# A change to a kernel

A Trainium2 kernel in Tile for eight cores. Each change is traced through the code before it is run; then its result is given, and at the end why.

## The inputs

From the reference program:

~~~python
kernel_name = 'mk_adj_resnorm_d2_adj_r2_4a912c'
~~~

The reference program's inputs, by name, type and shape, before any split over the cores:

~~~text
x: bfloat16 [5120, 64]
adj: bfloat16 [5120, 5120]
L0_gnn_W_u: bfloat16 [64, 64]
L0_gnn_diag_u: bfloat16 [2048]
L0_gnn_par_u: bfloat16 [2]
L0_gnn_W_i: bfloat16 [64, 64]
L0_gnn_diag_i: bfloat16 [3072]
L0_gnn_par_i: bfloat16 [2]
L0_gnn_ln_gamma: bfloat16 [64]
L0_gnn_ln_beta: bfloat16 [64]
L1_gnn_t: bfloat16 [1]
L1_gnn_B: bfloat16 [64, 64]
L1_gnn_W1: bfloat16 [65, 128]
L1_gnn_b1: bfloat16 [128]
L1_gnn_W2: bfloat16 [128, 64]
L1_gnn_b2: bfloat16 [64]
~~~

## The kernel

This version passes the check below.

~~~python
import concourse.bass as bass
import concourse.tile as tile
from concourse import mybir
from concourse.masks import make_identity
BF = mybir.dt.bfloat16
F32 = mybir.dt.float32
ALU = mybir.AluOpType
ACT = mybir.ActivationFunctionType
AX = mybir.AxisListType
N = 5120
D = 64
NC = 8
R = N // NC
P = 128
K = R // P
CB = R // P
T = N // P
NU = 2048
TU = NU // P
E1 = D + 1
PIECES = ((0,), (1, 2), (3, 4))
TAIL = ((0, 1, 2), (3, 4))
LEAD = 11
CHUNKS = (2, 3, 5, 5, 5, 5, 5, 5, 3, 2)
GATE = 3
def input_shard_spec():
    return {
        "adj": (None, ("core_a", "core_b", "hbm")),
        "x": (("core_a", "core_b", "hbm"), None),
    }
def kernel(tc, ins, outs):
    nc = tc.nc
    out = outs[0]
    x, adj = ins["x"], ins["adj"]
    groups = [list(range(NC))]
    with (
        tc.sbuf_pool(name="big", bufs=1) as big,
        tc.sbuf_pool(name="cst", bufs=1) as cst,
        tc.sbuf_pool(name="wk", bufs=1) as wk,
    ):
        nc.scalar.preload_act_table(ACT.Sqrt)
        xo = cst.tile([P, K, D], BF, name="xo")
        nc.sync.dma_start(out=xo[:], in_=x[:, :].rearrange("(k p) f -> p k f", p=P))
        w_sb = cst.tile([D, 2, D], BF, name="w_sb")
        dgr = cst.tile([T, P], BF, name="dgr")
        par = cst.tile([D, 2, 2], BF, name="par")
        nc.sync.dma_start(out=w_sb[:, 0, :], in_=ins["L0_gnn_W_u"][:, :])
        nc.sync.dma_start(out=w_sb[:, 1, :], in_=ins["L0_gnn_W_i"][:, :])
        nc.scalar.dma_start(out=dgr[0:TU, :], in_=ins["L0_gnn_diag_u"][:].rearrange("(t p) -> t p", p=P))
        nc.scalar.dma_start(out=dgr[TU:T, :], in_=ins["L0_gnn_diag_i"][:].rearrange("(t p) -> t p", p=P))
        nc.gpsimd.dma_start(out=par[:, 0, :], in_=ins["L0_gnn_par_u"][:].unsqueeze(0).broadcast_to([D, 2]))
        nc.gpsimd.dma_start(out=par[:, 1, :], in_=ins["L0_gnn_par_i"][:].unsqueeze(0).broadcast_to([D, 2]))
        a_sb = big.tile([P, T, R], BF, name="a_sb")
        a_view = adj[:, :].rearrange("(t p) c -> p t c", p=P)
        first = [sum(CHUNKS[:i]) for i in range(len(CHUNKS))]
        def load_a(i):
            nc.sync.dma_start(out=a_sb[:, first[i]:first[i] + CHUNKS[i], :], in_=a_view[:, first[i]:first[i] + CHUNKS[i], :])
        for i in range(GATE):
            load_a(i)
        ident = cst.tile([P, P], BF, name="ident")
        make_identity(nc, ident[:])
        eps = cst.tile([P, 1], F32, name="eps")
        nc.vector.memset(eps[:], 1e-5)
        pid_v = nc.vector.partition_id()
        pid_t = nc.tensor.partition_id()
        e_own = cst.tile([P, K, D], BF, name="e_own")
        e_sb = cst.tile([P, NC, K * D], BF, name="e_sb")
        at = big.tile([P, CB, T, P], BF, name="at")
        z_sb = cst.tile([P, CB, E1], BF, name="z_sb")
        nc.vector.memset(z_sb[:, :, D:E1], 1.0)
        bT = cst.tile([D, D], BF, name="bT")
        hb = cst.tile([P, 1], F32, name="hb")
        with (
            tc.psum_pool(name="pse", bufs=1) as pse,
            tc.psum_pool(name="psz", bufs=1) as psz,
            tc.psum_pool(name="pst", bufs=4) as pst,
        ):
            psx = pse.tile([P, 1024], BF, name="psx")
            xT = cst.tile([D, K, P], BF, name="xT")
            for k in range(K):
                nc.tensor.transpose(psx[0:D, k * P:(k + 1) * P], xo[:, k, :], ident[:])
            nc.scalar.copy(xT[:].rearrange("f k p -> f (k p)"), psx[0:D, 0:R])
            nc.tensor.transpose(psx[:, R:R + T], dgr[:, :], ident[0:T, 0:T])
            ws = cst.tile([D, 2], F32, name="ws")
            nc.vector.tensor_reduce(ws[:], w_sb[:], axis=AX.X, op=ALU.add)
            wm = cst.tile([D, 2, D], F32, name="wm")
            nc.vector.scalar_tensor_tensor(wm[:], ws[:].unsqueeze(2).broadcast_to([D, 2, D]), -1.0 / D, w_sb[:],
                                           op0=ALU.mult, op1=ALU.add)
            cpar = cst.tile([D, 2], F32, name="cpar")
            nc.vector.tensor_tensor(cpar[:], par[:, :, 0], par[:, :, 1], op=ALU.mult)
            w3 = cst.tile([D, 4 * D], BF, name="w3")
            for j, s in enumerate((0, 1, 1, 1)):
                nc.vector.tensor_scalar(w3[:, j * D:(j + 1) * D], wm[:, s, :], cpar[:, s:s + 1], None, op0=ALU.mult)
            pw = pse.tile([P, 512], F32, name="pw")
            for k in range(K):
                side = (pid_t * K + k) >> 4
                nc.tensor.matmul(pw[:, k * D:(k + 1) * D], lhsT=xT[:, k, :], rhs=w3[:, bass.ds(side * D, D)],
                                 start=True, stop=True)
            xs = cst.tile([P, K], F32, name="xs")
            nc.vector.tensor_reduce(xs[:], xo[:], axis=AX.X, op=ALU.add)
            xc = cst.tile([P, K, D], F32, name="xc")
            nc.vector.scalar_tensor_tensor(xc[:], xs[:].unsqueeze(2).broadcast_to([P, K, D]), -1.0 / D, xo[:],
                                           op0=ALU.mult, op1=ALU.add)
            dgc = cst.tile([P, K], F32, name="dgc")
            nc.vector.tensor_copy(dgc[:], psx[:, R:R + T][:, bass.ds(pid_v * K, K)])
            for k in range(K):
                nc.vector.scalar_tensor_tensor(e_own[:, k, :], pw[:, k * D:(k + 1) * D], dgc[:, k:k + 1], xc[:, k, :],
                                               op0=ALU.mult, op1=ALU.add)
            nc.vector.tensor_copy(a_sb[:, first[GATE], 0:1], e_own[:, K - 1, 0:1])
            with tc.collective(replica_groups=groups, shared_outs=[e_sb[:]], sems=1) as cc:
                (recv,) = cc.sems
                inc = cc.remote_dma_broadcast_einops(e_sb[:], e_own[:].rearrange("p k f -> p (k f)"), remote_sem=recv,
                                                     repeat="R p f -> S p R f")
                cc.wait_inc(recv, inc, acquire=[e_sb[:]])
            for i in range(GATE, len(CHUNKS)):
                load_a(i)
            vecs = cst.tile([P, 3, D], BF, name="vecs")
            for j, nm in enumerate(("L0_gnn_ln_gamma", "L0_gnn_ln_beta", "L1_gnn_b2")):
                nc.sync.dma_start(out=vecs[:, j, :], in_=ins[nm][:].unsqueeze(0).broadcast_to([P, D]))
            b_sb = cst.tile([D, D], BF, name="b_sb")
            nc.sync.dma_start(out=b_sb[:], in_=ins["L1_gnn_B"][:, :])
            w1 = cst.tile([D, P], BF, name="w1")
            nc.sync.dma_start(out=w1[:], in_=ins["L1_gnn_W1"][0:D, :])
            w1b = cst.tile([2, P], BF, name="w1b")
            nc.sync.dma_start(out=w1b[0:1, :], in_=ins["L1_gnn_W1"][D:D + 1, :])
            nc.sync.dma_start(out=w1b[1:2, :], in_=ins["L1_gnn_b1"][:].unsqueeze(0))
            tb = cst.tile([2, 1], BF, name="tb")
            nc.vector.memset(tb[:], 1.0)
            nc.sync.dma_start(out=tb[0:1, :], in_=ins["L1_gnn_t"][:].unsqueeze(0))
            w2 = cst.tile([P, D], BF, name="w2")
            nc.sync.dma_start(out=w2[:], in_=ins["L1_gnn_W2"][:, :])
            zp = psz.tile([P, CB, D], F32, name="zp")
            def transpose_tile(t):
                pt = pst.tile([P, CB, P], BF, name="pt")
                for c in range(CB):
                    nc.tensor.transpose(pt[:, c, :], a_sb[:, t, c * P:(c + 1) * P], ident[:])
                if t % 5 < 3:
                    nc.vector.tensor_copy(at[:, :, t, :], pt[:])
                else:
                    nc.scalar.copy(at[:, :, t, :], pt[:])
            def z_tile(t):
                for c in range(CB):
                    nc.tensor.matmul(zp[:, c, :], lhsT=a_sb[:, t, c * P:(c + 1) * P],
                                     rhs=e_sb[:, t // K, (t % K) * D:(t % K + 1) * D],
                                     start=(t == 0 and c == 0), stop=(t == T - 1), skip_group_check=True)
            done = 0
            for t in range(T):
                transpose_tile(t)
                while done < t + 1 and done < 2 * (t - LEAD):
                    z_tile(done)
                    done += 1
            while done < T:
                z_tile(done)
                done += 1
            nc.vector.tensor_copy(z_sb[:, 0:2, 0:D], zp[:, 0:2, :])
            nc.scalar.copy(z_sb[:, 2:CB, 0:D], zp[:, 2:CB, :])
            nc.tensor.transpose(psx[0:D, 0:D], b_sb[:], ident[0:D, 0:D])
            nc.vector.tensor_copy(bT[:], psx[0:D, 0:D])
            nc.tensor.matmul(pw[:, 0:1], lhsT=w1b[:], rhs=tb[:], start=True, stop=True)
            nc.vector.tensor_copy(hb[:], pw[:, 0:1])
        def bc(v, n):
            return v.unsqueeze(1).broadcast_to([P, n, D])
        res2 = wk.tile([P, K, D], F32, name="res2")
        nc.vector.scalar_tensor_tensor(res2[:], xo[:], 2.0, bc(vecs[:, 1, :], K), op0=ALU.mult, op1=ALU.add)
        hp = [wk.tile([P, NC, len(ks) * E1], BF, name=f"hp{i}") for i, ks in enumerate(PIECES)]
        hr = [wk.tile([P, NC, len(ks) * E1], BF, name=f"hr{i}") for i, ks in enumerate(PIECES)]
        gp = [wk.tile([P, NC, len(ks) * D], BF, name=f"gp{i}") for i, ks in enumerate(TAIL)]
        gr = [wk.tile([P, NC, len(ks) * D], BF, name=f"gr{i}") for i, ks in enumerate(TAIL)]
        fin = [wk.tile([P, NC, len(ks) * D], BF, name=f"fin{i}") for i, ks in enumerate(TAIL)]
        x1 = wk.tile([P, K, D], BF, name="x1")
        x1T = wk.tile([D, K, P], BF, name="x1T")
        xb = wk.tile([P, K, D], BF, name="xb")
        deg = wk.tile([P, K], F32, name="deg")
        y = wk.tile([P, K, D], F32, name="y")
        st = wk.tile([P, K, 6], F32, name="st")
        mv = wk.tile([P, 3, K, 2], F32, name="mv")
        sd = wk.tile([P, 3, K], F32, name="sd")
        rs = wk.tile([P, 3, K], F32, name="rs")
        sq = wk.tile([P, K, D], F32, name="sq")
        hg = wk.tile([P, K, D], F32, name="hg")
        base = wk.tile([P, K, D], BF, name="base")
        x1p = wk.tile([P, K, D], F32, name="x1p")
        hT = wk.tile([P, K, P], BF, name="hT")
        x2 = wk.tile([P, K, D], BF, name="x2")
        def rstd(j, lo, hi, var, scale):
            nc.scalar.activation(sd[:, j, lo:hi], var, ACT.Sqrt, bias=eps[:], scale=scale)
            nc.vector.reciprocal(rs[:, j, lo:hi], sd[:, j, lo:hi])
        def stats(j, k, src):
            nc.vector.bn_stats(out=st[:, k, :], in_=src)
            nc.vector.bn_aggr(out=mv[:, j, k, :], in_=st[:, k, :])
        with tc.psum_pool(name="msc", bufs=3) as msc:
            with tc.psum_pool(name="psh", bufs=4) as psh, \
                    tc.collective(replica_groups=groups, shared_outs=[h[:] for h in hr], sems=len(PIECES)) as cc:
                incs = []
                flip = True
                for i, ks in enumerate(PIECES):
                    n = len(ks)
                    step = min(512 // (n * E1), NC // 2)
                    for d0 in range(0, NC, step):
                        d1 = min(d0 + step, NC)
                        ph = psh.tile([P, 512], F32, name="ph")
                        for d in range(d0, d1):
                            for j, k in enumerate(ks):
                                o = ((d - d0) * n + j) * E1
                                for c in range(CB):
                                    nc.tensor.matmul(ph[:, o:o + E1], lhsT=at[:, c, d * K + k, :], rhs=z_sb[:, c, :],
                                                     start=(c == 0), stop=(c == CB - 1))
                        dst = hp[i][:, d0:d1, :].rearrange("p d f -> p (d f)")
                        if flip:
                            nc.vector.tensor_copy(dst, ph[:, 0:(d1 - d0) * n * E1])
                        else:
                            nc.scalar.copy(dst, ph[:, 0:(d1 - d0) * n * E1])
                        flip = not flip
                    incs.append(cc.remote_dma_broadcast_einops(hr[i][:], hp[i][:], remote_sem=cc.sems[i],
                                                               rearrange="R P S F -> S P R F"))
                for i in range(len(PIECES)):
                    cc.wait_inc(cc.sems[i], incs[i], acquire=[hr[i][:]])
            def hsum(i):
                n = len(PIECES[i])
                m = msc.tile([P, 512], F32, name="m")
                for r in range(NC):
                    nc.tensor.matmul(m[:, 0:n * E1], lhsT=ident[:], rhs=hr[i][:, r, :], start=(r == 0), stop=(r == NC - 1))
                return m[:, 0:n * E1].rearrange("p (k f) -> p k f", f=E1)
            def norms(i, hs):
                ks = PIECES[i]
                lo, hi = ks[0], ks[-1] + 1
                for j, k in enumerate(ks):
                    nc.scalar.activation(sq[:, k, :], hs[:, j, 0:D], ACT.Square, accum_out=mv[:, 0, k, 0:1])
                nc.vector.tensor_tensor(hg[:, lo:hi, :], hs[:, :, 0:D], bc(vecs[:, 0, :], hi - lo), op=ALU.mult)
                nc.vector.tensor_scalar(deg[:, lo:hi], hs[:, :, D], -1.0, None, op0=ALU.mult)
                rstd(0, lo, hi, mv[:, 0, lo:hi, 0], 1.0 / D)
                for k in ks:
                    nc.vector.scalar_tensor_tensor(y[:, k, :], hg[:, k, :], rs[:, 0, k:k + 1], res2[:, k, :],
                                                   op0=ALU.mult, op1=ALU.add)
                for k in ks:
                    stats(1, k, y[:, k, :])
                rstd(1, lo, hi, mv[:, 1, lo:hi, 1], 1.0)
                for k in ks:
                    nc.vector.tensor_scalar(x1[:, k, :], y[:, k, :], mv[:, 1, k, 0:1], rs[:, 1, k:k + 1],
                                            op0=ALU.subtract, op1=ALU.mult)
                nc.gpsimd.tensor_tensor(x1p[:, lo:hi, :], x1[:, lo:hi, :], bc(vecs[:, 2, :], hi - lo), op=ALU.add)
            def project(i):
                ks = PIECES[i]
                n, lo, hi = len(ks), ks[0], ks[-1] + 1
                m = msc.tile([P, 512], F32, name="m")
                pT = m[0:D, 256:256 + n * P // 2].bitcast(BF)
                for j, k in enumerate(ks):
                    nc.tensor.transpose(pT[:, j * P:(j + 1) * P], x1[:, k, :], ident[:])
                nc.vector.tensor_copy(x1T[:, lo:hi, :].rearrange("f k p -> f (k p)"), pT)
                for j, k in enumerate(ks):
                    nc.tensor.matmul(m[:, j * D:(j + 1) * D], lhsT=x1T[:, k, :], rhs=bT[:], start=True, stop=True)
                nc.scalar.copy(xb[:, lo:hi, :].rearrange("p k f -> p (k f)"), m[:, 0:n * D])
                for j, k in enumerate(ks):
                    nc.vector.scalar_tensor_tensor(x1p[:, k, :], m[:, j * D:(j + 1) * D], deg[:, k:k + 1], x1p[:, k, :],
                                                   op0=ALU.mult, op1=ALU.add)
            with tc.psum_pool(name="psg", bufs=1) as psg:
                acc = [psg.tile([P, NC, D], F32, name=f"acc{k}") for k in range(K)]
                def spread(k, cs):
                    for c in cs:
                        for d in range(NC):
                            nc.tensor.matmul(acc[k][:, d, :], lhsT=at[:, c, d * K + k, :], rhs=xb[:, c, :],
                                             start=(c == 0 and d == 0), stop=(c == CB - 1), skip_group_check=True)
                for i, ks in enumerate(PIECES):
                    norms(i, hsum(i))
                    project(i)
                    if i < len(PIECES) - 1:
                        for c in ks:
                            for k in range(K):
                                spread(k, (c,))
                with tc.collective(replica_groups=groups, shared_outs=[g[:] for g in gr], sems=2) as cc:
                    incs = []
                    for i, ks in enumerate(TAIL):
                        for j, k in enumerate(ks):
                            spread(k, PIECES[-1])
                            dst = gp[i][:].rearrange("p d (k f) -> p d k f", f=D)[:, :, j, :]
                            h = NC // 2
                            nc.vector.tensor_copy(dst[:, 0:h], acc[k][:, 0:h, :])
                            nc.scalar.copy(dst[:, h:], acc[k][:, h:, :])
                        incs.append(cc.remote_dma_broadcast_einops(gr[i][:], gp[i][:], remote_sem=cc.sems[i],
                                                                   rearrange="R P S F -> S P R F"))
                    for i in range(2):
                        cc.wait_inc(cc.sems[i], incs[i], acquire=[gr[i][:]])
                for lo, hi in ((0, 3), (3, 5)):
                    m = msc.tile([P, 512], F32, name="m")
                    w = (hi - lo) * P
                    nc.tensor.matmul(m[:, 0:w], lhsT=w1[:], rhs=x1T[:, lo:hi, :].rearrange("f k p -> f (k p)"),
                                     start=True, stop=True)
                    nc.scalar.activation(hT[:, lo:hi, :].rearrange("h k p -> h (k p)"), m[:, 0:w], ACT.Tanh, bias=hb[:])
                nc.scalar.preload_act_table(ACT.Sqrt)
                m = msc.tile([P, 512], F32, name="m")
                for k in range(K):
                    nc.tensor.matmul(m[:, k * D:(k + 1) * D], lhsT=hT[:, k, :], rhs=w2[:], start=True, stop=True)
                nc.vector.tensor_tensor(base[:].rearrange("p k f -> p (k f)"), m[:, 0:K * D],
                                        x1p[:].rearrange("p k f -> p (k f)"), op=ALU.add)
                with tc.collective(replica_groups=groups, shared_outs=[f[:] for f in fin], sems=2) as cc:
                    incs = []
                    for i, ks in enumerate(TAIL):
                        n, lo, hi = len(ks), ks[0], ks[-1] + 1
                        m = msc.tile([P, 512], F32, name="m")
                        nc.tensor.matmul(m[:, 0:n * D], lhsT=ident[:], rhs=base[:, lo:hi, :].rearrange("p k f -> p (k f)"),
                                         start=True, stop=False)
                        for r in range(NC):
                            nc.tensor.matmul(m[:, 0:n * D], lhsT=ident[:], rhs=gr[i][:, r, :],
                                             start=False, stop=(r == NC - 1))
                        for j, k in enumerate(ks):
                            stats(2, k, m[:, j * D:(j + 1) * D])
                        rstd(2, lo, hi, mv[:, 2, lo:hi, 1], 1.0)
                        for j, k in enumerate(ks):
                            nc.vector.tensor_scalar(x2[:, k, :], m[:, j * D:(j + 1) * D], mv[:, 2, k, 0:1],
                                                    rs[:, 2, k:k + 1], op0=ALU.subtract, op1=ALU.mult)
                        incs.append(cc.remote_dma_broadcast_einops(
                            fin[i][:], x2[:, lo:hi, :].rearrange("p k f -> p (k f)"), remote_sem=cc.sems[i],
                            repeat="R p f -> S p R f"))
                    for i in range(2):
                        cc.wait_inc(cc.sems[i], incs[i], acquire=[fin[i][:]])
        o_view = out[:, :].rearrange("(d k p) f -> p d k f", d=NC, p=P)
        for i, ks in enumerate(TAIL):
            for j, k in enumerate(ks):
                eng = nc.sync if k % 2 == 0 else nc.scalar
                eng.dma_start(out=o_view[:, :, k, :], in_=fin[i][:].rearrange("p d (k f) -> p d k f", f=D)[:, :, j, :])
~~~

## The check

Each version is built for the chip and then run in the instruction-level simulator with its race detector on. The run must end, and the outputs must be finite and agree with the reference within bounds. A version can fail by a data race, a semaphore race, a deadlock, NaN or inf, wrong values, a read of memory that it has not written, or a refusal by the build. The simulator fills memory that was never written with NaN and refuses most reads of bytes that still belong to an earlier tile. Tile gives a tile its slot at its first write; tiles of one tag take their slots in the order in which the code first writes them, while other ready work may be reordered; a deadlock over slots is found when the kernel is built.

## Change 1, to the kernel above

~~~diff
--- before.py
+++ after.py
@@ -18,11 +18,11 @@
 NU = 2048
 TU = NU // P
 E1 = D + 1
-PIECES = ((0,), (1, 2), (3, 4))
+HALF = NC // 2
 TAIL = ((0, 1, 2), (3, 4))
+CHUNKS = (2, 2, 3, 3, 3, 5, 5, 5, 5, 4, 2, 1)
+GATE = 5
 LEAD = 11
-CHUNKS = (2, 3, 5, 5, 5, 5, 5, 5, 3, 2)
-GATE = 3
 def input_shard_spec():
     return {
         "adj": (None, ("core_a", "core_b", "hbm")),
@@ -33,36 +33,37 @@
     out = outs[0]
     x, adj = ins["x"], ins["adj"]
     groups = [list(range(NC))]
+    q = tc.keep_in_program_order
     with (
         tc.sbuf_pool(name="big", bufs=1) as big,
         tc.sbuf_pool(name="cst", bufs=1) as cst,
         tc.sbuf_pool(name="wk", bufs=1) as wk,
     ):
-        nc.scalar.preload_act_table(ACT.Sqrt)
+        pid_t = nc.tensor.partition_id()
+        pid_v = nc.vector.partition_id()
+        ident = cst.tile([P, P], BF, name="ident")
+        make_identity(nc, ident[:])
         xo = cst.tile([P, K, D], BF, name="xo")
-        nc.sync.dma_start(out=xo[:], in_=x[:, :].rearrange("(k p) f -> p k f", p=P))
         w_sb = cst.tile([D, 2, D], BF, name="w_sb")
         dgr = cst.tile([T, P], BF, name="dgr")
         par = cst.tile([D, 2, 2], BF, name="par")
-        nc.sync.dma_start(out=w_sb[:, 0, :], in_=ins["L0_gnn_W_u"][:, :])
-        nc.sync.dma_start(out=w_sb[:, 1, :], in_=ins["L0_gnn_W_i"][:, :])
-        nc.scalar.dma_start(out=dgr[0:TU, :], in_=ins["L0_gnn_diag_u"][:].rearrange("(t p) -> t p", p=P))
-        nc.scalar.dma_start(out=dgr[TU:T, :], in_=ins["L0_gnn_diag_i"][:].rearrange("(t p) -> t p", p=P))
-        nc.gpsimd.dma_start(out=par[:, 0, :], in_=ins["L0_gnn_par_u"][:].unsqueeze(0).broadcast_to([D, 2]))
-        nc.gpsimd.dma_start(out=par[:, 1, :], in_=ins["L0_gnn_par_i"][:].unsqueeze(0).broadcast_to([D, 2]))
         a_sb = big.tile([P, T, R], BF, name="a_sb")
         a_view = adj[:, :].rearrange("(t p) c -> p t c", p=P)
         first = [sum(CHUNKS[:i]) for i in range(len(CHUNKS))]
         def load_a(i):
-            nc.sync.dma_start(out=a_sb[:, first[i]:first[i] + CHUNKS[i], :], in_=a_view[:, first[i]:first[i] + CHUNKS[i], :])
+            q(nc.sync.dma_start(out=a_sb[:, first[i]:first[i] + CHUNKS[i], :],
+                                in_=a_view[:, first[i]:first[i] + CHUNKS[i], :]))
+        nc.sync.dma_start(out=xo[:], in_=x[:, :].rearrange("(k p) f -> p k f", p=P))
         for i in range(GATE):
             load_a(i)
-        ident = cst.tile([P, P], BF, name="ident")
-        make_identity(nc, ident[:])
+        q(nc.scalar.dma_start(out=w_sb[:, 0, :], in_=ins["L0_gnn_W_u"][:, :]))
+        q(nc.scalar.dma_start(out=w_sb[:, 1, :], in_=ins["L0_gnn_W_i"][:, :]))
+        q(nc.scalar.dma_start(out=par[:, 0, :], in_=ins["L0_gnn_par_u"][:].unsqueeze(0).broadcast_to([D, 2])))
+        q(nc.gpsimd.dma_start(out=par[:, 1, :], in_=ins["L0_gnn_par_i"][:].unsqueeze(0).broadcast_to([D, 2])))
+        q(nc.gpsimd.dma_start(out=dgr[0:TU, :], in_=ins["L0_gnn_diag_u"][:].rearrange("(t p) -> t p", p=P)))
+        q(nc.gpsimd.dma_start(out=dgr[TU:T, :], in_=ins["L0_gnn_diag_i"][:].rearrange("(t p) -> t p", p=P)))
         eps = cst.tile([P, 1], F32, name="eps")
         nc.vector.memset(eps[:], 1e-5)
-        pid_v = nc.vector.partition_id()
-        pid_t = nc.tensor.partition_id()
         e_own = cst.tile([P, K, D], BF, name="e_own")
         e_sb = cst.tile([P, NC, K * D], BF, name="e_sb")
         at = big.tile([P, CB, T, P], BF, name="at")
@@ -70,43 +71,69 @@
         nc.vector.memset(z_sb[:, :, D:E1], 1.0)
         bT = cst.tile([D, D], BF, name="bT")
         hb = cst.tile([P, 1], F32, name="hb")
+        vecs = cst.tile([P, 3, D], BF, name="vecs")
+        b_sb = cst.tile([D, D], BF, name="b_sb")
+        w1 = cst.tile([D, P], BF, name="w1")
+        w1b = cst.tile([2, P], BF, name="w1b")
+        tb = cst.tile([2, 1], BF, name="tb")
+        w2 = cst.tile([P, D], BF, name="w2")
+        nc.vector.memset(tb[:], 1.0)
         with (
             tc.psum_pool(name="pse", bufs=1) as pse,
             tc.psum_pool(name="psz", bufs=1) as psz,
             tc.psum_pool(name="pst", bufs=4) as pst,
         ):
+            zp = psz.tile([P, CB, D], F32, name="zp")
+            def transpose_tile(t, vector):
+                pt = pst.tile([P, CB, P], BF, name="pt")
+                for c in range(CB):
+                    q(nc.tensor.transpose(pt[:, c, :], a_sb[:, t, c * P:(c + 1) * P], ident[:]))
+                if vector:
+                    q(nc.vector.tensor_copy(at[:, :, t, :], pt[:]))
+                else:
+                    q(nc.scalar.copy(at[:, :, t, :], pt[:]))
+            def z_tile(t):
+                for c in range(CB):
+                    q(nc.tensor.matmul(zp[:, c, :], lhsT=a_sb[:, t, c * P:(c + 1) * P],
+                                       rhs=e_sb[:, t // K, (t % K) * D:(t % K + 1) * D],
+                                       start=(t == 0 and c == 0), stop=(t == T - 1), skip_group_check=True))
             psx = pse.tile([P, 1024], BF, name="psx")
             xT = cst.tile([D, K, P], BF, name="xT")
             for k in range(K):
-                nc.tensor.transpose(psx[0:D, k * P:(k + 1) * P], xo[:, k, :], ident[:])
-            nc.scalar.copy(xT[:].rearrange("f k p -> f (k p)"), psx[0:D, 0:R])
-            nc.tensor.transpose(psx[:, R:R + T], dgr[:, :], ident[0:T, 0:T])
+                q(nc.tensor.transpose(psx[0:D, k * P:(k + 1) * P], xo[:, k, :], ident[:]))
+            q(nc.vector.tensor_copy(xT[:].rearrange("f k p -> f (k p)"), psx[0:D, 0:R]))
+            xs = cst.tile([P, K], F32, name="xs")
+            q(nc.vector.tensor_reduce(xs[:], xo[:], axis=AX.X, op=ALU.add))
+            xc = cst.tile([P, K, D], F32, name="xc")
+            q(nc.vector.scalar_tensor_tensor(xc[:], xs[:].unsqueeze(2).broadcast_to([P, K, D]), -1.0 / D, xo[:],
+                                             op0=ALU.mult, op1=ALU.add))
+            transpose_tile(0, False)
+            transpose_tile(1, False)
             ws = cst.tile([D, 2], F32, name="ws")
-            nc.vector.tensor_reduce(ws[:], w_sb[:], axis=AX.X, op=ALU.add)
+            q(nc.vector.tensor_reduce(ws[:], w_sb[:], axis=AX.X, op=ALU.add))
             wm = cst.tile([D, 2, D], F32, name="wm")
-            nc.vector.scalar_tensor_tensor(wm[:], ws[:].unsqueeze(2).broadcast_to([D, 2, D]), -1.0 / D, w_sb[:],
-                                           op0=ALU.mult, op1=ALU.add)
+            q(nc.vector.scalar_tensor_tensor(wm[:], ws[:].unsqueeze(2).broadcast_to([D, 2, D]), -1.0 / D, w_sb[:],
+                                             op0=ALU.mult, op1=ALU.add))
             cpar = cst.tile([D, 2], F32, name="cpar")
-            nc.vector.tensor_tensor(cpar[:], par[:, :, 0], par[:, :, 1], op=ALU.mult)
+            q(nc.vector.tensor_tensor(cpar[:], par[:, :, 0], par[:, :, 1], op=ALU.mult))
             w3 = cst.tile([D, 4 * D], BF, name="w3")
-            for j, s in enumerate((0, 1, 1, 1)):
-                nc.vector.tensor_scalar(w3[:, j * D:(j + 1) * D], wm[:, s, :], cpar[:, s:s + 1], None, op0=ALU.mult)
+            q(nc.vector.tensor_scalar(w3[:, 0:D], wm[:, 0, :], cpar[:, 0:1], None, op0=ALU.mult))
+            q(nc.vector.tensor_scalar(w3[:, D:].rearrange("f (j g) -> f j g", g=D),
+                                      wm[:, 1:2, :].broadcast_to([D, 3, D]), cpar[:, 1:2], None, op0=ALU.mult))
+            psd = pse.tile([P, T], BF, name="psd")
+            q(nc.tensor.transpose(psd[:], dgr[:, :], ident[0:T, 0:T]))
             pw = pse.tile([P, 512], F32, name="pw")
             for k in range(K):
                 side = (pid_t * K + k) >> 4
-                nc.tensor.matmul(pw[:, k * D:(k + 1) * D], lhsT=xT[:, k, :], rhs=w3[:, bass.ds(side * D, D)],
-                                 start=True, stop=True)
-            xs = cst.tile([P, K], F32, name="xs")
-            nc.vector.tensor_reduce(xs[:], xo[:], axis=AX.X, op=ALU.add)
-            xc = cst.tile([P, K, D], F32, name="xc")
-            nc.vector.scalar_tensor_tensor(xc[:], xs[:].unsqueeze(2).broadcast_to([P, K, D]), -1.0 / D, xo[:],
-                                           op0=ALU.mult, op1=ALU.add)
+                q(nc.tensor.matmul(pw[:, k * D:(k + 1) * D], lhsT=xT[:, k, :], rhs=w3[:, bass.ds(side * D, D)],
+                                   start=True, stop=True))
             dgc = cst.tile([P, K], F32, name="dgc")
-            nc.vector.tensor_copy(dgc[:], psx[:, R:R + T][:, bass.ds(pid_v * K, K)])
+            q(nc.vector.tensor_copy(dgc[:], psd[:, bass.ds(pid_v * K, K)]))
             for k in range(K):
-                nc.vector.scalar_tensor_tensor(e_own[:, k, :], pw[:, k * D:(k + 1) * D], dgc[:, k:k + 1], xc[:, k, :],
-                                               op0=ALU.mult, op1=ALU.add)
-            nc.vector.tensor_copy(a_sb[:, first[GATE], 0:1], e_own[:, K - 1, 0:1])
+                q(nc.vector.scalar_tensor_tensor(e_own[:, k, :], pw[:, k * D:(k + 1) * D], dgc[:, k:k + 1], xc[:, k, :],
+                                                 op0=ALU.mult, op1=ALU.add))
+            g0 = first[GATE]
+            q(nc.vector.tensor_copy(a_sb[:, g0:T, 0], e_own[:, K - 1, 0:T - g0]))
             with tc.collective(replica_groups=groups, shared_outs=[e_sb[:]], sems=1) as cc:
                 (recv,) = cc.sems
                 inc = cc.remote_dma_broadcast_einops(e_sb[:], e_own[:].rearrange("p k f -> p (k f)"), remote_sem=recv,
@@ -114,200 +141,211 @@
                 cc.wait_inc(recv, inc, acquire=[e_sb[:]])
             for i in range(GATE, len(CHUNKS)):
                 load_a(i)
-            vecs = cst.tile([P, 3, D], BF, name="vecs")
+            q(nc.sync.dma_start(out=b_sb[:], in_=ins["L1_gnn_B"][:, :]))
             for j, nm in enumerate(("L0_gnn_ln_gamma", "L0_gnn_ln_beta", "L1_gnn_b2")):
-                nc.sync.dma_start(out=vecs[:, j, :], in_=ins[nm][:].unsqueeze(0).broadcast_to([P, D]))
-            b_sb = cst.tile([D, D], BF, name="b_sb")
-            nc.sync.dma_start(out=b_sb[:], in_=ins["L1_gnn_B"][:, :])
-            w1 = cst.tile([D, P], BF, name="w1")
-            nc.sync.dma_start(out=w1[:], in_=ins["L1_gnn_W1"][0:D, :])
-            w1b = cst.tile([2, P], BF, name="w1b")
-            nc.sync.dma_start(out=w1b[0:1, :], in_=ins["L1_gnn_W1"][D:D + 1, :])
-            nc.sync.dma_start(out=w1b[1:2, :], in_=ins["L1_gnn_b1"][:].unsqueeze(0))
-            tb = cst.tile([2, 1], BF, name="tb")
-            nc.vector.memset(tb[:], 1.0)
-            nc.sync.dma_start(out=tb[0:1, :], in_=ins["L1_gnn_t"][:].unsqueeze(0))
-            w2 = cst.tile([P, D], BF, name="w2")
-            nc.sync.dma_start(out=w2[:], in_=ins["L1_gnn_W2"][:, :])
-            zp = psz.tile([P, CB, D], F32, name="zp")
-            def transpose_tile(t):
-                pt = pst.tile([P, CB, P], BF, name="pt")
-                for c in range(CB):
-                    nc.tensor.transpose(pt[:, c, :], a_sb[:, t, c * P:(c + 1) * P], ident[:])
-                if t % 5 < 3:
-                    nc.vector.tensor_copy(at[:, :, t, :], pt[:])
-                else:
-                    nc.scalar.copy(at[:, :, t, :], pt[:])
-            def z_tile(t):
-                for c in range(CB):
-                    nc.tensor.matmul(zp[:, c, :], lhsT=a_sb[:, t, c * P:(c + 1) * P],
-                                     rhs=e_sb[:, t // K, (t % K) * D:(t % K + 1) * D],
-                                     start=(t == 0 and c == 0), stop=(t == T - 1), skip_group_check=True)
+                q(nc.sync.dma_start(out=vecs[:, j, :], in_=ins[nm][:].unsqueeze(0).broadcast_to([P, D])))
+            q(nc.sync.dma_start(out=w1[:], in_=ins["L1_gnn_W1"][0:D, :]))
+            q(nc.sync.dma_start(out=w2[:], in_=ins["L1_gnn_W2"][:, :]))
+            q(nc.sync.dma_start(out=w1b[0:1, :], in_=ins["L1_gnn_W1"][D:D + 1, :]))
+            q(nc.sync.dma_start(out=w1b[1:2, :], in_=ins["L1_gnn_b1"][:].unsqueeze(0)))
+            q(nc.sync.dma_start(out=tb[0:1, :], in_=ins["L1_gnn_t"][:].unsqueeze(0)))
             done = 0
-            for t in range(T):
-                transpose_tile(t)
+            for t in range(2, T):
+                transpose_tile(t, t % 5 < 3)
                 while done < t + 1 and done < 2 * (t - LEAD):
                     z_tile(done)
                     done += 1
             while done < T:
                 z_tile(done)
                 done += 1
-            nc.vector.tensor_copy(z_sb[:, 0:2, 0:D], zp[:, 0:2, :])
-            nc.scalar.copy(z_sb[:, 2:CB, 0:D], zp[:, 2:CB, :])
-            nc.tensor.transpose(psx[0:D, 0:D], b_sb[:], ident[0:D, 0:D])
-            nc.vector.tensor_copy(bT[:], psx[0:D, 0:D])
-            nc.tensor.matmul(pw[:, 0:1], lhsT=w1b[:], rhs=tb[:], start=True, stop=True)
-            nc.vector.tensor_copy(hb[:], pw[:, 0:1])
-        def bc(v, n):
-            return v.unsqueeze(1).broadcast_to([P, n, D])
-        res2 = wk.tile([P, K, D], F32, name="res2")
-        nc.vector.scalar_tensor_tensor(res2[:], xo[:], 2.0, bc(vecs[:, 1, :], K), op0=ALU.mult, op1=ALU.add)
-        hp = [wk.tile([P, NC, len(ks) * E1], BF, name=f"hp{i}") for i, ks in enumerate(PIECES)]
-        hr = [wk.tile([P, NC, len(ks) * E1], BF, name=f"hr{i}") for i, ks in enumerate(PIECES)]
+            q(nc.scalar.copy(z_sb[:, 0:2, 0:D], zp[:, 0:2, :]))
+            q(nc.vector.tensor_copy(z_sb[:, 2:CB, 0:D], zp[:, 2:CB, :]))
+        hp = [wk.tile([P, NC, E1], BF, name=f"hp{k}") for k in range(K)]
+        hr = [wk.tile([P, NC, E1], BF, name=f"hr{k}") for k in range(K)]
         gp = [wk.tile([P, NC, len(ks) * D], BF, name=f"gp{i}") for i, ks in enumerate(TAIL)]
         gr = [wk.tile([P, NC, len(ks) * D], BF, name=f"gr{i}") for i, ks in enumerate(TAIL)]
         fin = [wk.tile([P, NC, len(ks) * D], BF, name=f"fin{i}") for i, ks in enumerate(TAIL)]
+        res2 = wk.tile([P, K, D], F32, name="res2")
+        gam = wk.tile([P, E1], F32, name="gam")
         x1 = wk.tile([P, K, D], BF, name="x1")
         x1T = wk.tile([D, K, P], BF, name="x1T")
         xb = wk.tile([P, K, D], BF, name="xb")
-        deg = wk.tile([P, K], F32, name="deg")
+        hg = wk.tile([P, K, E1], F32, name="hg")
         y = wk.tile([P, K, D], F32, name="y")
         st = wk.tile([P, K, 6], F32, name="st")
         mv = wk.tile([P, 3, K, 2], F32, name="mv")
         sd = wk.tile([P, 3, K], F32, name="sd")
         rs = wk.tile([P, 3, K], F32, name="rs")
         sq = wk.tile([P, K, D], F32, name="sq")
-        hg = wk.tile([P, K, D], F32, name="hg")
         base = wk.tile([P, K, D], BF, name="base")
         x1p = wk.tile([P, K, D], F32, name="x1p")
+        dx = wk.tile([P, K, D], F32, name="dx")
         hT = wk.tile([P, K, P], BF, name="hT")
         x2 = wk.tile([P, K, D], BF, name="x2")
-        def rstd(j, lo, hi, var, scale):
-            nc.scalar.activation(sd[:, j, lo:hi], var, ACT.Sqrt, bias=eps[:], scale=scale)
-            nc.vector.reciprocal(rs[:, j, lo:hi], sd[:, j, lo:hi])
-        def stats(j, k, src):
-            nc.vector.bn_stats(out=st[:, k, :], in_=src)
-            nc.vector.bn_aggr(out=mv[:, j, k, :], in_=st[:, k, :])
+        def bc(v, n):
+            return v.unsqueeze(1).broadcast_to([P, n, D])
+        q(nc.gpsimd.memset(gam[:, D:E1], 1.0))
+        q(nc.gpsimd.tensor_copy(gam[:, 0:D], vecs[:, 0, :]))
+        q(nc.gpsimd.tensor_tensor(res2[:], xo[:], bc(vecs[:, 1, :], K), op=ALU.add))
+        q(nc.gpsimd.tensor_tensor(res2[:], res2[:], xo[:], op=ALU.add))
         with tc.psum_pool(name="msc", bufs=3) as msc:
-            with tc.psum_pool(name="psh", bufs=4) as psh, \
-                    tc.collective(replica_groups=groups, shared_outs=[h[:] for h in hr], sems=len(PIECES)) as cc:
-                incs = []
-                flip = True
-                for i, ks in enumerate(PIECES):
-                    n = len(ks)
-                    step = min(512 // (n * E1), NC // 2)
-                    for d0 in range(0, NC, step):
-                        d1 = min(d0 + step, NC)
-                        ph = psh.tile([P, 512], F32, name="ph")
-                        for d in range(d0, d1):
-                            for j, k in enumerate(ks):
-                                o = ((d - d0) * n + j) * E1
-                                for c in range(CB):
-                                    nc.tensor.matmul(ph[:, o:o + E1], lhsT=at[:, c, d * K + k, :], rhs=z_sb[:, c, :],
-                                                     start=(c == 0), stop=(c == CB - 1))
-                        dst = hp[i][:, d0:d1, :].rearrange("p d f -> p (d f)")
-                        if flip:
-                            nc.vector.tensor_copy(dst, ph[:, 0:(d1 - d0) * n * E1])
-                        else:
-                            nc.scalar.copy(dst, ph[:, 0:(d1 - d0) * n * E1])
-                        flip = not flip
-                    incs.append(cc.remote_dma_broadcast_einops(hr[i][:], hp[i][:], remote_sem=cc.sems[i],
-                                                               rearrange="R P S F -> S P R F"))
-                for i in range(len(PIECES)):
-                    cc.wait_inc(cc.sems[i], incs[i], acquire=[hr[i][:]])
-            def hsum(i):
-                n = len(PIECES[i])
-                m = msc.tile([P, 512], F32, name="m")
+            m = msc.tile([P, 512], F32, name="m")
+            mb = m[0:D, 0:D // 2].bitcast(BF)
+            q(nc.tensor.transpose(mb, b_sb[:], ident[0:D, 0:D]))
+            q(nc.vector.tensor_copy(bT[:], mb))
+            m = msc.tile([P, 512], F32, name="m")
+            q(nc.tensor.matmul(m[:, 0:1], lhsT=w1b[:], rhs=tb[:], start=True, stop=True))
+            q(nc.vector.tensor_copy(hb[:], m[:, 0:1]))
+            items = []
+            def add(time, fn, *args):
+                items.append((time, len(items), fn, args))
+            ph, hs, xm = {}, {}, {}
+            def h_part(k, half):
+                t = ph[k, half] = psh.tile([P, 512], F32, name="ph")
+                for d in range(HALF):
+                    for c in range(CB):
+                        q(nc.tensor.matmul(t[:, d * E1:(d + 1) * E1], lhsT=at[:, c, (half * HALF + d) * K + k, :],
+                                           rhs=z_sb[:, c, :], start=(c == 0), stop=(c == CB - 1)))
+            def h_out(k, half):
+                dst = hp[k][:, half * HALF:(half + 1) * HALF, :].rearrange("p d f -> p (d f)")
+                if half == 0:
+                    q(nc.vector.tensor_copy(dst, ph[k, half][:, 0:HALF * E1]))
+                else:
+                    q(nc.scalar.copy(dst, ph[k, half][:, 0:HALF * E1]))
+            def h_send(k):
+                inc = cc.remote_dma_broadcast_einops(hr[k][:], hp[k][:], remote_sem=cc.sems[k],
+                                                     rearrange="R P S F -> S P R F")
+                cc.wait_inc(cc.sems[k], inc, acquire=[hr[k][:]])
+            def h_sum(k):
+                t = hs[k] = msc.tile([P, 512], F32, name="m")
                 for r in range(NC):
-                    nc.tensor.matmul(m[:, 0:n * E1], lhsT=ident[:], rhs=hr[i][:, r, :], start=(r == 0), stop=(r == NC - 1))
-                return m[:, 0:n * E1].rearrange("p (k f) -> p k f", f=E1)
-            def norms(i, hs):
-                ks = PIECES[i]
-                lo, hi = ks[0], ks[-1] + 1
-                for j, k in enumerate(ks):
-                    nc.scalar.activation(sq[:, k, :], hs[:, j, 0:D], ACT.Square, accum_out=mv[:, 0, k, 0:1])
-                nc.vector.tensor_tensor(hg[:, lo:hi, :], hs[:, :, 0:D], bc(vecs[:, 0, :], hi - lo), op=ALU.mult)
-                nc.vector.tensor_scalar(deg[:, lo:hi], hs[:, :, D], -1.0, None, op0=ALU.mult)
-                rstd(0, lo, hi, mv[:, 0, lo:hi, 0], 1.0 / D)
-                for k in ks:
-                    nc.vector.scalar_tensor_tensor(y[:, k, :], hg[:, k, :], rs[:, 0, k:k + 1], res2[:, k, :],
-                                                   op0=ALU.mult, op1=ALU.add)
-                for k in ks:
-                    stats(1, k, y[:, k, :])
-                rstd(1, lo, hi, mv[:, 1, lo:hi, 1], 1.0)
-                for k in ks:
-                    nc.vector.tensor_scalar(x1[:, k, :], y[:, k, :], mv[:, 1, k, 0:1], rs[:, 1, k:k + 1],
-                                            op0=ALU.subtract, op1=ALU.mult)
-                nc.gpsimd.tensor_tensor(x1p[:, lo:hi, :], x1[:, lo:hi, :], bc(vecs[:, 2, :], hi - lo), op=ALU.add)
-            def project(i):
-                ks = PIECES[i]
-                n, lo, hi = len(ks), ks[0], ks[-1] + 1
-                m = msc.tile([P, 512], F32, name="m")
-                pT = m[0:D, 256:256 + n * P // 2].bitcast(BF)
-                for j, k in enumerate(ks):
-                    nc.tensor.transpose(pT[:, j * P:(j + 1) * P], x1[:, k, :], ident[:])
-                nc.vector.tensor_copy(x1T[:, lo:hi, :].rearrange("f k p -> f (k p)"), pT)
-                for j, k in enumerate(ks):
-                    nc.tensor.matmul(m[:, j * D:(j + 1) * D], lhsT=x1T[:, k, :], rhs=bT[:], start=True, stop=True)
-                nc.scalar.copy(xb[:, lo:hi, :].rearrange("p k f -> p (k f)"), m[:, 0:n * D])
-                for j, k in enumerate(ks):
-                    nc.vector.scalar_tensor_tensor(x1p[:, k, :], m[:, j * D:(j + 1) * D], deg[:, k:k + 1], x1p[:, k, :],
-                                                   op0=ALU.mult, op1=ALU.add)
+                    q(nc.tensor.matmul(t[:, 0:E1], lhsT=ident[:], rhs=hr[k][:, r, :], start=(r == 0), stop=(r == NC - 1)))
+            def square(k):
+                q(nc.scalar.activation(sq[:, k, :], hs[k][:, 0:D], ACT.Square, accum_out=mv[:, 0, k, 0:1]))
+            def times_gamma(k):
+                q(nc.vector.tensor_tensor(hg[:, k, :], hs[k][:, 0:E1], gam[:], op=ALU.mult))
+            def root(j, lo, hi, var, scale):
+                q(nc.scalar.activation(sd[:, j, lo:hi], var, ACT.Sqrt, bias=eps[:], scale=scale))
+            def recip(j, lo, hi):
+                q(nc.vector.reciprocal(rs[:, j, lo:hi], sd[:, j, lo:hi]))
+            def residual(k):
+                q(nc.vector.scalar_tensor_tensor(y[:, k, :], hg[:, k, 0:D], rs[:, 0, k:k + 1], res2[:, k, :],
+                                                 op0=ALU.mult, op1=ALU.add))
+            def bn(k, src):
+                q(nc.vector.bn_stats(out=st[:, k, :], in_=src))
+            def bn2(j, k):
+                q(nc.vector.bn_aggr(out=mv[:, j, k, :], in_=st[:, k, :]))
+            def norm2(k):
+                q(nc.vector.tensor_scalar(x1[:, k, :], y[:, k, :], mv[:, 1, k, 0:1], rs[:, 1, k:k + 1],
+                                          op0=ALU.subtract, op1=ALU.mult))
+            def flip(k):
+                t = xm[k] = msc.tile([P, 512], F32, name="m")
+                q(nc.tensor.transpose(t[0:D, 256:256 + P // 2].bitcast(BF), x1[:, k, :], ident[:]))
+            def flip_out(k):
+                q(nc.vector.tensor_copy(x1T[:, k, :], xm[k][0:D, 256:256 + P // 2].bitcast(BF)))
+            def proj(k):
+                q(nc.tensor.matmul(xm[k][:, 0:D], lhsT=x1T[:, k, :], rhs=bT[:], start=True, stop=True))
+            def proj_out(k):
+                if k < 3:
+                    q(nc.scalar.copy(xb[:, k, :], xm[k][:, 0:D]))
+                else:
+                    q(nc.vector.tensor_copy(xb[:, k, :], xm[k][:, 0:D]))
+            s0 = (3.3, 4.9, 6.5, 7.7, 9.4)
+            f0 = (6.55, 8.5, 10.2, 11.6, 13.0)
+            m0 = (7.46, 9.3, 11.0, 12.4, 13.8)
+            for k in range(K):
+                b = 1.32 * k
+                add(b, h_part, k, 0)
+                add(b + .75, h_out, k, 0)
+                add(b + .67, h_part, k, 1)
+                add(b + 1.42, h_out, k, 1)
+                add(b + 1.43, h_send, k)
+                s = s0[k]
+                add(s, h_sum, k)
+                add(s + .45, square, k)
+                add(s + .50, times_gamma, k)
+                add(s + .78, root, 0, k, k + 1, mv[:, 0, k, 0:1], 1.0 / D)
+                add(s + 1.1, recip, 0, k, k + 1)
+                add(s + 1.3, residual, k)
+                add(s + 1.62, bn, k, y[:, k, :])
+                add(s + 1.88, bn2, 1, k)
+                add(s + 2.1, root, 1, k, k + 1, mv[:, 1, k, 1:2], 1.0)
+                add(s + 2.42, recip, 1, k, k + 1)
+                add(s + 2.62, norm2, k)
+                add(f0[k], flip, k)
+                add(f0[k] + .3, flip_out, k)
+                add(m0[k], proj, k)
+                add(m0[k] + .3, proj_out, k)
+            def run(lo, hi):
+                for time, _, fn, args in sorted(items):
+                    if lo <= time < hi:
+                        fn(*args)
+            with tc.collective(replica_groups=groups, shared_outs=[h[:] for h in hr], sems=K) as cc:
+                with tc.psum_pool(name="psh", bufs=4) as psh:
+                    run(-1, 6.9)
             with tc.psum_pool(name="psg", bufs=1) as psg:
                 acc = [psg.tile([P, NC, D], F32, name=f"acc{k}") for k in range(K)]
-                def spread(k, cs):
-                    for c in cs:
+                def spread(c, ks):
+                    for k in ks:
                         for d in range(NC):
-                            nc.tensor.matmul(acc[k][:, d, :], lhsT=at[:, c, d * K + k, :], rhs=xb[:, c, :],
-                                             start=(c == 0 and d == 0), stop=(c == CB - 1), skip_group_check=True)
-                for i, ks in enumerate(PIECES):
-                    norms(i, hsum(i))
-                    project(i)
-                    if i < len(PIECES) - 1:
-                        for c in ks:
-                            for k in range(K):
-                                spread(k, (c,))
+                            q(nc.tensor.matmul(acc[k][:, d, :], lhsT=at[:, c, d * K + k, :], rhs=xb[:, c, :],
+                                               start=(c == 0 and d == 0), stop=(c == CB - 1), skip_group_check=True))
+                hid = {}
+                def hidden(lo, hi):
+                    t = hid[lo] = msc.tile([P, 512], F32, name="m")
+                    q(nc.tensor.matmul(t[:, 0:(hi - lo) * P], lhsT=w1[:], rhs=x1T[:, lo:hi, :].rearrange("f k p -> f (k p)"),
+                                       start=True, stop=True))
+                def hidden_out(lo, hi):
+                    q(nc.scalar.activation(hT[:, lo:hi, :].rearrange("h k p -> h (k p)"), hid[lo][:, 0:(hi - lo) * P],
+                                           ACT.Tanh, bias=hb[:]))
+                for c in range(CB - 1):
+                    add(f0[c + 1] - .5, spread, c, (0, 1))
+                    add(f0[c + 1] + .1, spread, c, (2, 3, 4))
+                add(13.05, hidden, 0, 3)
+                add(13.3, hidden_out, 0, 3)
+                add(13.9, hidden, 3, 5)
+                add(14.2, hidden_out, 3, 5)
+                run(6.9, 99)
+                q(nc.gpsimd.tensor_tensor(x1p[:], x1[:], bc(vecs[:, 2, :], K), op=ALU.add))
                 with tc.collective(replica_groups=groups, shared_outs=[g[:] for g in gr], sems=2) as cc:
                     incs = []
                     for i, ks in enumerate(TAIL):
                         for j, k in enumerate(ks):
-                            spread(k, PIECES[-1])
+                            spread(CB - 1, (k,))
                             dst = gp[i][:].rearrange("p d (k f) -> p d k f", f=D)[:, :, j, :]
-                            h = NC // 2
-                            nc.vector.tensor_copy(dst[:, 0:h], acc[k][:, 0:h, :])
-                            nc.scalar.copy(dst[:, h:], acc[k][:, h:, :])
+                            q(nc.vector.tensor_copy(dst[:, 0:HALF], acc[k][:, 0:HALF, :]))
+                            q(nc.scalar.copy(dst[:, HALF:], acc[k][:, HALF:, :]))
                         incs.append(cc.remote_dma_broadcast_einops(gr[i][:], gp[i][:], remote_sem=cc.sems[i],
                                                                    rearrange="R P S F -> S P R F"))
                     for i in range(2):
                         cc.wait_inc(cc.sems[i], incs[i], acquire=[gr[i][:]])
-                for lo, hi in ((0, 3), (3, 5)):
-                    m = msc.tile([P, 512], F32, name="m")
-                    w = (hi - lo) * P
-                    nc.tensor.matmul(m[:, 0:w], lhsT=w1[:], rhs=x1T[:, lo:hi, :].rearrange("f k p -> f (k p)"),
-                                     start=True, stop=True)
-                    nc.scalar.activation(hT[:, lo:hi, :].rearrange("h k p -> h (k p)"), m[:, 0:w], ACT.Tanh, bias=hb[:])
-                nc.scalar.preload_act_table(ACT.Sqrt)
+                q(nc.scalar.preload_act_table(ACT.Sqrt))
+                q(nc.vector.tensor_tensor(dx[:], xb[:], hg[:, :, D:E1].broadcast_to([P, K, D]), op=ALU.mult))
+                q(nc.vector.tensor_tensor(x1p[:], x1p[:], dx[:], op=ALU.subtract))
                 m = msc.tile([P, 512], F32, name="m")
                 for k in range(K):
-                    nc.tensor.matmul(m[:, k * D:(k + 1) * D], lhsT=hT[:, k, :], rhs=w2[:], start=True, stop=True)
-                nc.vector.tensor_tensor(base[:].rearrange("p k f -> p (k f)"), m[:, 0:K * D],
-                                        x1p[:].rearrange("p k f -> p (k f)"), op=ALU.add)
+                    q(nc.tensor.matmul(m[:, k * D:(k + 1) * D], lhsT=hT[:, k, :], rhs=w2[:], start=True, stop=True))
+                q(nc.vector.tensor_tensor(base[:].rearrange("p k f -> p (k f)"), m[:, 0:K * D],
+                                          x1p[:].rearrange("p k f -> p (k f)"), op=ALU.add))
                 with tc.collective(replica_groups=groups, shared_outs=[f[:] for f in fin], sems=2) as cc:
                     incs = []
                     for i, ks in enumerate(TAIL):
                         n, lo, hi = len(ks), ks[0], ks[-1] + 1
                         m = msc.tile([P, 512], F32, name="m")
-                        nc.tensor.matmul(m[:, 0:n * D], lhsT=ident[:], rhs=base[:, lo:hi, :].rearrange("p k f -> p (k f)"),
-                                         start=True, stop=False)
+                        q(nc.tensor.matmul(m[:, 0:n * D], lhsT=ident[:], rhs=base[:, lo:hi, :].rearrange("p k f -> p (k f)"),
+                                           start=True, stop=False))
                         for r in range(NC):
-                            nc.tensor.matmul(m[:, 0:n * D], lhsT=ident[:], rhs=gr[i][:, r, :],
-                                             start=False, stop=(r == NC - 1))
+                            q(nc.tensor.matmul(m[:, 0:n * D], lhsT=ident[:], rhs=gr[i][:, r, :],
+                                               start=False, stop=(r == NC - 1)))
                         for j, k in enumerate(ks):
-                            stats(2, k, m[:, j * D:(j + 1) * D])
-                        rstd(2, lo, hi, mv[:, 2, lo:hi, 1], 1.0)
+                            bn(k, m[:, j * D:(j + 1) * D])
+                        for k in ks:
+                            bn2(2, k)
+                        root(2, lo, hi, mv[:, 2, lo:hi, 1], 1.0)
+                        recip(2, lo, hi)
                         for j, k in enumerate(ks):
-                            nc.vector.tensor_scalar(x2[:, k, :], m[:, j * D:(j + 1) * D], mv[:, 2, k, 0:1],
-                                                    rs[:, 2, k:k + 1], op0=ALU.subtract, op1=ALU.mult)
+                            q(nc.vector.tensor_scalar(x2[:, k, :], m[:, j * D:(j + 1) * D], mv[:, 2, k, 0:1],
+                                                      rs[:, 2, k:k + 1], op0=ALU.subtract, op1=ALU.mult))
                         incs.append(cc.remote_dma_broadcast_einops(
                             fin[i][:], x2[:, lo:hi, :].rearrange("p k f -> p (k f)"), remote_sem=cc.sems[i],
                             repeat="R p f -> S p R f"))
~~~

### Trace

1. The diff, hunk by hunk.
 - Constants: `PIECES` goes, `HALF = 4` arrives, `CHUNKS` has twelve entries, `GATE = 5`.
 - Setup: `q = tc.keep_in_program_order`; identity, partition ids and DMAs are reordered; small loads change queue.
 - First stage: transposes of tiles 0 and 1 come early; `psd` is a new PSUM tile; `w3` is written in two instructions; the gate write covers `a_sb[:, g0:T, 0]`.
 - Small tiles `vecs`, `b_sb`, `w1`, `w1b`, `tb`, `w2` are allocated earlier and loaded after the adjacency; `bT` and `hb` move to `msc`.
 - Middle: per-block `hp{k}`/`hr{k}`, five semaphores, and an `items` list sorted by hand-written times and emitted by `run`.
 - Tail: `x1p` comes from GpSimd over all blocks; the degree term is `dx`; `hidden` moves into the list.

2. Do the chunks cover the adjacency? 2+2+3+3+3 = 13, then 5·4 = 20 makes 33, then 4+2+1 makes 40 = T. `g0` = 13, so the gate copies 27 columns, `e_own[:, 4, 0:27]`, into tiles 13 to 39, column 0. The loads with i ≥ 5 are emitted later and overwrite all of tiles 13 to 39. Tiles 0 and 1 lie in chunk 0, loaded before the gate. Covered.

3. Does PSUM fit? In the first stage `psx` is 2048 B, `psd` 80 B padded to one bank, `pw` one bank, `zp` 1280 B in one, and `pst` four of 1280 B: 8 banks of 8. In the middle `msc` 3 + `psh` 4 = 7, then `msc` 3 + five `acc` of 8·64·4 = 2048 B = 8. Full, without excess.

4. Operands of the first stage. `psd` is a BF transpose of `dgr[40, 128]` with `ident[0:40, 0:40]`, read as `psd[:, bass.ds(pid_v * 5, 5)]` up to 40. `w3[:, D:]` is 192 wide, viewed as [D, 3, D], from `wm[:, 1:2, :]` broadcast; sides 0 and 1 both find columns. GpSimd touches only `gam`, `vecs`, `res2`, `xo`, `x1` and `x1p`, all in SBUF, so the Trainium skill's rule that GpSimd has no PSUM access is kept. `vecs` is loaded before `gam` reads it, and `gam[:, D:E1]` is memset to 1, so `hg[:, k, 64]` holds the degree.

5. Do the `h` items keep order? For k = 0: part 0 at 0, part 1 at .67, outs at .75 and 1.42, send at 1.43. For k = 4, b = 5.28, send at 6.71, below 6.9, so every `psh` use lies inside its pool. Live `ph` tiles never exceed three of four slots. `h_sum` times 3.3, 4.9, 6.5, 7.7, 9.4 come after sends at 1.43, 2.75, 4.07, 5.39, 6.71, each send immediately followed by its `wait_inc` with `acquire`. Each k has its own semaphore, `cc.sems[k]`, and all cores emit the same order, so no increment meets another wait. The first three `h_sum` reads sit inside the open collective; the `acquire=[hr[k][:]]` line has already been emitted.

6. Can slots of tag `m` lock? First-write order: bT, hb, hs0, hs1, hs2, xm0 (6.55), hs3 (7.7), xm1 (8.5), hs4 (9.4), xm2 (10.2), xm3 (11.6), xm4 (13.0), hid0 (13.05), hid3 (13.9). Each is sure of a slot once the tiles up to three places earlier have finished: hs3 after hs1 (5.4), xm1 after hs2 (7.0), hs4 after xm0 (7.76), xm2 after hs3 (8.2), xm3 after xm1 (9.6), xm4 after hs4 (9.9), hid0 after xm2 (11.3), hid3 after xm3 (12.7). All precede in program order, so no cycle over these slots.

7. Does each chain write before it reads? For k = 0: `norm2` at 5.92, `flip` 6.55, `flip_out` 6.85, `proj` 7.46, `proj_out` 7.76. `norm2` for k = 1 to 4 falls at 7.52, 9.12, 10.32, 12.02 against flips at 8.5, 10.2, 11.6, 13.0. `hidden(0, 3)` at 13.05 follows `flip_out(2)` at 10.5; `hidden(3, 5)` at 13.9 follows `flip_out(4)` at 13.3. These hold.

8. Does `spread` read `xb[:, c, :]` after `proj_out(c)` writes it? The times are `add(f0[c + 1] - .5, spread, c, (0, 1))` and `add(m0[k] + .3, proj_out, k)`.
 - c = 0: 8.5 − .5 = 8.0 against 7.46 + .3 = 7.76. In order.
 - c = 1: 10.2 − .5 = 9.7 against 9.3 + .3 = 9.6. In order.
 - c = 2: 11.6 − .5 = 11.1 against 11.0 + .3 = 11.3. The reader comes first.
 - c = 3: 13.0 − .5 = 12.5 against 12.4 + .3 = 12.7. The reader comes first again.

 The second groups, (2, 3, 4), fall at 11.7 and 13.1, after their writers.

9. Could anything still order that read behind the write? `run` does `for time, _, fn, args in sorted(items)` and calls each function at once, so the matmuls `rhs=xb[:, c, :]` with c = 2, for `acc[0]` and `acc[1]`, are traced when only `xb[:, 0, :]` and `xb[:, 1, :]` have writers. Tile derives dependencies from traced accesses; the later copy becomes a write after a read, and is made to wait for the matmuls. No race results, because that pair is ordered, only the wrong way round.

10. What do those bytes hold? `xb` is a `wk` tile with one buffer, its own name, and no earlier memset. It has its slot since `proj_out(0)`, but columns 128 to 191 of each partition have no earlier writer. In the simulator they are NaN fill, so 16 matmuls take NaN into `acc[0]` and `acc[1]`; c = 3 repeats it. Those sums would pass through `gp`, `gr` and the last normalisation to the output.

11. The tail, briefly: `x1p` reads all five `x1`; `dx` reads `xb` and `hg` after all writes; `x1p - dx` keeps the sign of the former `-1.0` degree. `bn2` and `root` match the former `stats` and `rstd`. Nothing there is met earlier.

12. Weighing. Space, slots, semaphores and operand rules showed no failure. The read of `xb[:, 2, :]` at 11.1 before its writer at 11.3 is certain on every schedule, since trace order itself is wrong. The root event is a read of never-written memory; NaN in the accumulators is its consequence and the nearest alternative name. The forecast is a failure by an unwritten read.

Verdict before the run: it reads memory that it has not written, or goes out of bounds (chance of passing: 4 in 100).

### Result

The version read memory that it had not written, or went out of bounds.

~~~text
concourse.bass_interp.WorkerFailure: Worker process crashed during simulation: 1 (exit code 1), 2 (exit code 1), 3 (exit code 1), 4 (exit code 1), 5 (exit code 1), 6 (exit code 1), 7 (exit code 1), 8 (exit code 1)
Worker 1 raised RuntimeError: Attempt to read data for sbuf tensor xb_718 (id: 53) accessed memory that's uninitialized
(The other workers' errors are in this exception's `raised`, and on stderr.)
~~~

## Trying a fix

Step 8 found this fault. The uninitialized bytes of `xb_718` are `xb[:, 2, :]`, and c = 3 repeats it. The first `spread` group must sort after `proj_out(c)`. Moving its one offset cures both blocks and leaves the `flip` and `proj` times alone.

~~~diff
--- before.py
+++ after.py
@@ -300,5 +300,5 @@
                                            ACT.Tanh, bias=hb[:]))
                 for c in range(CB - 1):
-                    add(f0[c + 1] - .5, spread, c, (0, 1))
+                    add(f0[c + 1] - .2, spread, c, (0, 1))
                     add(f0[c + 1] + .1, spread, c, (2, 3, 4))
                 add(13.05, hidden, 0, 3)
~~~

The first groups now fall at 8.3, 10.0, 11.4 and 12.8, after the copies at 7.76, 9.6, 11.3 and 12.7, and still before the next `flip`. No tile, slot or count changes, and each accumulator keeps its order of c. The remaining risk is a fault that the crash hid, in the `dx` tail or in the sums now placed inside the open collective; neither shows one on paper, so a pass is likely. Chance of passing: 86 in 100.

The patched version passed the check.

The pass confirms that moving the first `spread` groups behind the `xb` copies removes the unwritten read. It cures the fault: the matmuls now wait for real data, no check is touched, and the change's plan stays. On TensorE the order of instructions is the same as before. Only `spread` 2 and 3 needed moving; their `m0` entries were another place to mend. The patched version was not run on a chip.

## Why change 1 failed

The rule is that memory must be written before it is read, and Tile takes its dependencies from the order in which the code issues the accesses. The message shows the first half broken, and the loop in `run` sets that order. Before the change, the middle loop called `project(i)`, which wrote `xb`, before any `spread` of those blocks, so program order itself protected the read.

A chip would be harmed too (not run): the code has it multiply leftover SBUF bytes into `acc[0]` and `acc[1]` for c = 2 and 3, giving wrong sums.

The trace in hindsight. The forecast was right. Step 8 decided it by setting each reader's time against its writer's, and steps 9 and 10 followed the read to unwritten bytes. The `norm2` times of step 7 and the slot times of step 6 stand when recounted. Step 4's list of what GpSimd touches is short: among other things, GpSimd also issues the DMAs into `dgr` and `par[:, 1, :]`, both in SBUF; its conclusion holds, since no GpSimd operand in this kernel is in PSUM. It also names only sides 0 and 1, while `(pid_t * K + k) >> 4` reaches 39 >> 4 = 2; the second write of `w3` fills that group of columns too, so nothing fails there. The run stopped at the read itself, so the NaN sums that step 10 follows were not reached, nor was the tail of step 11; the patched version's pass covers that tail in the simulator.

To carry over. When a kernel's emission order comes from hand-written times, compute each consumer's time against its producer's for every index, not just the first, because under Tile a read traced before its write is never made to wait for it.
